# A change to a kernel

A Trainium2 kernel in raw Bass. Each change is traced through the code before it is run; then its result is given, and at the end why.

## The reference

~~~python
import numpy as np
import jax
import jax.numpy as jnp
def _softmax(x, axis=-1):
    return jax.nn.softmax(x, axis=axis)
def _gelu(x):
    return jax.nn.gelu(x, approximate=True)
def _silu(x):
    return jax.nn.silu(x)
def _sigmoid(x):
    return jax.nn.sigmoid(x)
def _layernorm(x, axis=-1, eps=1e-05):
    m = jnp.mean(x, axis=axis, keepdims=True)
    v = jnp.var(x, axis=axis, keepdims=True)
    return (x - m) / jnp.sqrt(v + eps)
def _scatter_add(tgt, idx, src, axis=0):
    return tgt.at[idx].add(src)
def _segment_sum(src, seg, n):
    return jax.ops.segment_sum(src, seg, n)
kernel_name = 'mk_adj_resnorm_d1_adj_r2_49085e'
def setup_inputs(seed: int=0):
    np.random.seed(seed)
    _w = jnp.asarray
    def _rec_inputs():
        import jax
        import jax.numpy as jnp
        _gk = jax.random.key(seed)
        x = -0.0006008 + 1.001 * jax.random.normal(jax.random.fold_in(_gk, 1), (8192, 128), jnp.float32)
        _a = jax.random.bernoulli(jax.random.fold_in(_gk, 2), 0.000976562, (8192, 8192))
        _a = jnp.logical_or(_a, jnp.eye(8192, dtype=bool))
        _af = _a.astype(jnp.float32)
        _af = _af * jax.random.uniform(jax.random.fold_in(_gk, 3), (8192, 8192), jnp.float32, 0.05, 1)
        adj = _af
        return (x, adj)
    x, adj = _rec_inputs()
    def _L0_gnn_setup():
        import jax, jax.numpy as jnp
        import numpy as np
        N = 5000
        F = 128
        key = jax.random.key(seed)
        k1, k2 = jax.random.split(key)
        x = jax.random.normal(k1, (N, F), dtype=jnp.float32)
        A = jax.random.uniform(k2, (N, N), dtype=jnp.float32)
        W = jnp.ones((F,), dtype=jnp.float32)
        return {'input': x, 'A': A, 'W': W}
    _L0_gnn_all = _L0_gnn_setup()
    _L0_gnn_in = {k: v for k, v in _L0_gnn_all.items() if k in ('W',)}
    del _L0_gnn_all
    return {'x': x, 'adj': adj, 'L0_gnn_W': _L0_gnn_in['W']}
def reference(x, adj, L0_gnn_W):
    import jax
    import jax.numpy as jnp
    def _L0_gnn_ref(input, A, W):
        import jax, jax.numpy as jnp
        import numpy as np
        N = 5000
        F = 128
        hidden = input * W
        return A @ hidden
    x = _layernorm(x + _L0_gnn_ref(x, adj, L0_gnn_W), axis=-1)
    return x
_drawn_inputs = setup_inputs
def setup_inputs(seed=0):
    import zlib
    import numpy as np
    out = dict(_drawn_inputs(seed))
    spreads = {'L0_gnn_W': (1.0, 0.2)}
    factors = {}
    for name, (base, spread) in spreads.items():
        noise = np.random.default_rng([zlib.crc32(name.encode()), seed]).standard_normal(out[name].shape)
        drawn = base * np.exp(spread * noise) if base else spread * noise
        out[name] = jnp.asarray(drawn.astype(out[name].dtype))
    for name, factor in factors.items():
        out[name] = (out[name] * factor).astype(out[name].dtype)
    return out
~~~

## The kernel

This version passes the check below.

~~~python
from contextlib import ExitStack
import concourse.bass as bass
from concourse import mybir
F32 = mybir.dt.float32
F32R = mybir.dt.float32r
ALU = mybir.AluOpType
ACT = mybir.ActivationFunctionType
P = 128
ROWS = 512
CHUNKS = 4
RING = 4
EPS = 1e-5
COPY_AFTER = 3
TURN_AFTER = 1
STATS_AFTER = 6
SQRT_AFTER = 8
NORM_AFTER = 10
STORE_AFTER = 15
def resnorm_program(nc, x, adj, w, ident, out):
    _, NC, F = x.shape
    TILES = adj.shape[0]
    TPG = NC // CHUNKS
    GROUPS = TILES // TPG
    BLOCKS = ROWS // P
    LAPS = TPG // RING
    assert F == P and TPG % RING == 0 and GROUPS * ROWS == NC * P
    with ExitStack() as ctx:
        def sb(name, shape, dt=F32):
            return ctx.enter_context(nc.sbuf_tensor(name, shape, dt))
        def sem(name):
            return ctx.enter_context(nc.semaphore(name))
        x_sb = sb("x_sb", [P, NC, F])
        h_hi = sb("h_hi", [P, NC, F], F32R)
        h_lo = sb("h_lo", [P, NC, F], F32R)
        h_full = sb("h_full", [P, 2, CHUNKS, F])
        w_sb = sb("w_sb", [P, F])
        ident_sb = sb("ident_sb", [P, P])
        raw = sb("raw", [P, RING, CHUNKS, ROWS])
        a_hi = sb("a_hi", [P, RING, CHUNKS, ROWS], F32R)
        a_lo = sb("a_lo", [P, RING, CHUNKS, ROWS], F32R)
        yT = sb("yT", [P, ROWS])
        z = sb("z", [P, BLOCKS, F])
        stats = sb("stats", [P, BLOCKS, 6])
        mean = sb("mean", [P, BLOCKS])
        gap = sb("gap", [P, BLOCKS])
        within = sb("within", [P, BLOCKS])
        var = sb("var", [P, BLOCKS])
        root = sb("root", [P, BLOCKS])
        rstd0 = sb("rstd0", [P, BLOCKS])
        newton = sb("newton", [P, BLOCKS])
        rstd = sb("rstd", [P, BLOCKS])
        o_sb = sb("o_sb", [P, BLOCKS, F])
        sums = ctx.enter_context(nc.psum_tensor("sums", [P, 2, ROWS], F32))
        turned = ctx.enter_context(nc.psum_tensor("turned", [P, BLOCKS, F], F32))
        consts_loaded = sem("consts_loaded")
        x_loaded = [sem(f"x_loaded{i}") for i in range(2)]
        tile_loaded = [sem(f"tile_loaded{s}") for s in range(RING)]
        h_made = sem("h_made")
        h_hi_made = sem("h_hi_made")
        h_lo_made = sem("h_lo_made")
        hi_made = sem("hi_made")
        lo_made = sem("lo_made")
        tile_used = sem("tile_used")
        sums_copied = sem("sums_copied")
        sums_turned = sem("sums_turned")
        z_made = sem("z_made")
        vec_step = sem("vec_step")
        var_made = sem("var_made")
        root_made = sem("root_made")
        rows_made = sem("rows_made")
        rows_stored = sem("rows_stored")
        STATS_STEPS = 1 + BLOCKS + 6
        VEC_STEPS = STATS_STEPS + 5
        block = ctx.enter_context(nc.Block())
        @block.sync
        def _(sp):
            def load(g, k):
                slot = k % RING
                sp.dma_start(raw[:, slot], adj[g * TPG + k]).then_inc(tile_loaded[slot], 16)
            def store(g):
                sp.wait_ge(rows_made, (g + 1) * BLOCKS)
                sp.dma_start(out[g], o_sb[:, :, :]).then_inc(rows_stored, 16)
            sp.dma_start(w_sb[:, :], w[:, :].to_broadcast([P, F])).then_inc(consts_loaded, 16)
            sp.dma_start(ident_sb[:, :], ident).then_inc(consts_loaded, 16)
            for k in range(TPG):
                cs = slice(k * CHUNKS, (k + 1) * CHUNKS)
                if k >= 2:
                    sp.wait_ge(h_made, k - 1)
                sp.dma_start(x_sb[:, cs], x[:, cs]).then_inc(x_loaded[k % 2], 16)
                if k >= RING:
                    sp.wait_ge(lo_made, k - RING + 1)
                load(0, k)
            with sp.Fori(1, GROUPS) as g:
                for k in range(TPG):
                    sp.wait_ge(lo_made, g * TPG + (k - RING + 1))
                    load(g, k)
                store(g - 1)
            store(GROUPS - 1)
            sp.wait_ge(rows_stored, 16 * GROUPS)
        @block.scalar
        def _(act):
            def split_tile(g, k):
                slot = k % RING
                act.wait_ge(tile_loaded[slot], (g * LAPS + (k // RING + 1)) * 16)
                if not (isinstance(g, int) and g == 0 and k < RING):
                    act.wait_ge(tile_used, g * TPG + (k - RING + 1))
                act.activation(a_hi[:, slot], raw[:, slot], ACT.Copy).then_inc(hi_made, 1)
            def copy_sums(g, bank):
                act.wait_ge(tile_used, (g + 1) * TPG)
                act.activation(yT[:, :], sums[:, bank], ACT.Copy).then_inc(sums_copied, 1)
            def take_root(g):
                act.wait_ge(var_made, g + 1)
                act.activation(root[:, :], var[:, :], ACT.Sqrt).then_inc(root_made, 1)
            for k in range(TPG):
                cs = slice(k * CHUNKS, (k + 1) * CHUNKS)
                act.wait_ge(h_made, k + 1)
                act.activation(h_hi[:, cs], h_full[:, k % 2], ACT.Copy).then_inc(h_hi_made, 1)
                split_tile(0, k)
            with act.Fori(1, GROUPS) as g:
                for k in range(TPG):
                    split_tile(g, k)
                    if k == COPY_AFTER:
                        copy_sums(g - 1, (g - 1) % 2)
                    if k == SQRT_AFTER:
                        take_root(g - 1)
            copy_sums(GROUPS - 1, (GROUPS - 1) % 2)
            take_root(GROUPS - 1)
        @block.gpsimd
        def _(pool):
            for k in range(TPG):
                cs = slice(k * CHUNKS, (k + 1) * CHUNKS)
                pool.wait_ge(h_hi_made, k + 1)
                pool.tensor_tensor(h_lo[:, cs], h_full[:, k % 2], h_hi[:, cs].bitcast(F32),
                                   ALU.subtract).then_inc(h_lo_made, 1)
        @block.vector
        def _(vec):
            def split_tile(g, k):
                slot = k % RING
                vec.wait_ge(hi_made, g * TPG + (k + 1))
                vec.tensor_tensor(a_lo[:, slot], raw[:, slot], a_hi[:, slot].bitcast(F32),
                                  ALU.subtract).then_inc(lo_made, 1)
            def residual_and_stats(g):
                done = g * VEC_STEPS
                vec.wait_ge(sums_turned, g + 1)
                vec.tensor_tensor(z[:, :, :], turned[:, :, :], x_sb[:, bass.ds(g * BLOCKS, BLOCKS)],
                                  ALU.add).then_inc(vec_step, 1)
                vec.wait_ge(vec_step, done + 1)
                for b in range(BLOCKS):
                    vec.bn_stats(stats[:, b], z[:, b]).then_inc(vec_step, 1)
                vec.wait_ge(vec_step, done + (1 + BLOCKS))
                vec.tensor_tensor(mean[:, :], stats[:, :, 1], stats[:, :, 4], ALU.add).then_inc(vec_step, 1)
                vec.tensor_tensor(gap[:, :], stats[:, :, 1], stats[:, :, 4], ALU.subtract).then_inc(vec_step, 1)
                vec.tensor_tensor(within[:, :], stats[:, :, 2], stats[:, :, 5], ALU.add).then_inc(vec_step, 1)
                vec.wait_ge(vec_step, done + (4 + BLOCKS))
                vec.tensor_scalar(mean[:, :], mean[:, :], 0.5, None, ALU.mult).then_inc(vec_step, 1)
                vec.tensor_tensor(gap[:, :], gap[:, :], gap[:, :], ALU.mult).then_inc(vec_step, 1)
                vec.tensor_scalar(within[:, :], within[:, :], 1.0 / F, EPS, ALU.mult, ALU.add)\
                   .then_inc(vec_step, 1)
                vec.wait_ge(vec_step, done + (7 + BLOCKS))
                vec.scalar_tensor_tensor(out=var[:, :], in0=gap[:, :], scalar=0.25, in1=within[:, :],
                                         op0=ALU.mult, op1=ALU.add).then_inc(var_made, 1)
            def normalise(g):
                done = g * VEC_STEPS + STATS_STEPS
                vec.wait_ge(root_made, g + 1)
                vec.reciprocal(rstd0[:, :], root[:, :]).then_inc(vec_step, 1)
                vec.wait_ge(vec_step, done + 1)
                vec.tensor_tensor(newton[:, :], rstd0[:, :], rstd0[:, :], ALU.mult).then_inc(vec_step, 1)
                vec.wait_ge(vec_step, done + 2)
                vec.tensor_tensor(newton[:, :], newton[:, :], var[:, :], ALU.mult).then_inc(vec_step, 1)
                vec.wait_ge(vec_step, done + 3)
                vec.tensor_scalar(newton[:, :], newton[:, :], -0.5, 1.5, ALU.mult, ALU.add)\
                   .then_inc(vec_step, 1)
                vec.wait_ge(vec_step, done + 4)
                vec.tensor_tensor(rstd[:, :], rstd0[:, :], newton[:, :], ALU.mult).then_inc(vec_step, 1)
                vec.wait_ge(vec_step, done + 5)
                if not (isinstance(g, int) and g == 0):
                    vec.wait_ge(rows_stored, g * 16)
                for b in range(BLOCKS):
                    vec.tensor_scalar(o_sb[:, b], z[:, b], mean[:, b:b + 1], rstd[:, b:b + 1],
                                      ALU.subtract, ALU.mult).then_inc(rows_made, 1)
            def hidden(k):
                cs = slice(k * CHUNKS, (k + 1) * CHUNKS)
                vec.wait_ge(x_loaded[k % 2], 16 * (k // 2 + 1))
                if k >= 2:
                    vec.wait_ge(h_lo_made, k - 1)
                vec.tensor_tensor(h_full[:, k % 2], x_sb[:, cs],
                                  w_sb[:, :].unsqueeze(1).to_broadcast([P, CHUNKS, F]),
                                  ALU.mult).then_inc(h_made, 1)
            vec.wait_ge(consts_loaded, 32)
            hidden(0)
            for k in range(TPG):
                if k + 1 < TPG:
                    hidden(k + 1)
                split_tile(0, k)
            with vec.Fori(1, GROUPS) as g:
                for k in range(TPG):
                    split_tile(g, k)
                    if k == STATS_AFTER:
                        residual_and_stats(g - 1)
                    if k == NORM_AFTER:
                        normalise(g - 1)
            residual_and_stats(GROUPS - 1)
            normalise(GROUPS - 1)
        @block.tensor
        def _(pe):
            def products(g, k, bank):
                slot = k % RING
                pe.wait_ge(hi_made, g * TPG + (k + 1))
                for c in range(CHUNKS):
                    pe.matmul(sums[:, bank], h_hi[:, k * CHUNKS + c], a_hi[:, slot, c],
                              start=(k == 0 and c == 0), stop=False)
                    pe.matmul(sums[:, bank], h_lo[:, k * CHUNKS + c], a_hi[:, slot, c],
                              start=False, stop=False)
                pe.wait_ge(lo_made, g * TPG + (k + 1))
                for c in range(CHUNKS):
                    mm = pe.matmul(sums[:, bank], h_hi[:, k * CHUNKS + c], a_lo[:, slot, c],
                                   start=False, stop=(k == TPG - 1 and c == CHUNKS - 1))
                mm.then_inc(tile_used, 1)
            def turn(g):
                pe.wait_ge(sums_copied, g + 1)
                for b in range(BLOCKS):
                    t = pe.transpose(turned[:, b], yT[:, b * P:(b + 1) * P], ident_sb[:, :])
                t.then_inc(sums_turned, 1)
            for k in range(TPG):
                pe.wait_ge(h_lo_made, k + 1)
                products(0, k, 0)
            pe.wait_ge(consts_loaded, 32)
            with pe.Fori(1, GROUPS) as g:
                for k in range(TPG):
                    products(g, k, g % 2)
                    if k == TURN_AFTER:
                        turn(g - 1)
            turn(GROUPS - 1)
def kernel(x, adj, L0_gnn_W):
    import numpy as np
    import concourse.bacc as bacc
    from concourse.bass_utils import run_bass_kernel_spmd
    n, f = x.shape
    groups, chunks = n // ROWS, n // P
    arrays = {
        "x_l": np.ascontiguousarray(np.asarray(x).reshape(chunks, P, f).transpose(1, 0, 2)),
        "adj_l": np.ascontiguousarray(
            np.asarray(adj).reshape(groups, ROWS, chunks // CHUNKS, CHUNKS, P).transpose(0, 2, 4, 3, 1)
        ).reshape(groups * chunks // CHUNKS, P, CHUNKS, ROWS),
        "w_l": np.asarray(L0_gnn_W).reshape(1, f),
        "ident_l": np.eye(P, dtype=np.float32),
    }
    nc = bacc.Bacc("TRN2", target_bir_lowering=False, num_devices=1)
    aps = [nc.dram_tensor(name, a.shape, F32, kind="ExternalInput").ap() for name, a in arrays.items()]
    out = nc.dram_tensor("out_l", [groups, P, ROWS // P, f], F32, kind="ExternalOutput").ap()
    resnorm_program(nc, *aps, out)
    r = run_bass_kernel_spmd(nc, [arrays], core_ids=[0])
    return r.results[0]["out_l"].transpose(0, 2, 1, 3).reshape(n, f)
~~~

## The check

Each version is built for the chip and then run in the instruction-level simulator with its race detector on. The run must end, and the outputs must be finite and agree with the reference within bounds. A version can fail by a data race, a semaphore race, a deadlock, NaN or inf, wrong values, a read of memory that it has not written, or a refusal by the build. The simulator fills memory that was never written with NaN and refuses most reads of bytes that still belong to an earlier tile.

## Change 1, to the kernel above

~~~diff
--- before.py
+++ after.py
@@ -30,8 +30,8 @@
         def sem(name):
             return ctx.enter_context(nc.semaphore(name))
         x_sb = sb("x_sb", [P, NC, F])
-        h_hi = sb("h_hi", [P, NC, F], F32R)
-        h_lo = sb("h_lo", [P, NC, F], F32R)
+        h_hi = sb("h_hi", [P, NC, F])
+        h_lo = sb("h_lo", [P, NC, F])
         h_full = sb("h_full", [P, 2, CHUNKS, F])
         w_sb = sb("w_sb", [P, F])
         ident_sb = sb("ident_sb", [P, P])
@@ -89,10 +89,12 @@
                 sp.dma_start(x_sb[:, cs], x[:, cs]).then_inc(x_loaded[k % 2], 16)
                 if k >= RING:
                     sp.wait_ge(lo_made, k - RING + 1)
+                    sp.wait_ge(tile_used, k - RING + 1)
                 load(0, k)
             with sp.Fori(1, GROUPS) as g:
                 for k in range(TPG):
                     sp.wait_ge(lo_made, g * TPG + (k - RING + 1))
+                    sp.wait_ge(tile_used, g * TPG + (k - RING + 1))
                     load(g, k)
                 store(g - 1)
             store(GROUPS - 1)
@@ -207,14 +209,10 @@
                 slot = k % RING
                 pe.wait_ge(hi_made, g * TPG + (k + 1))
                 for c in range(CHUNKS):
-                    pe.matmul(sums[:, bank], h_hi[:, k * CHUNKS + c], a_hi[:, slot, c],
-                              start=(k == 0 and c == 0), stop=False)
-                    pe.matmul(sums[:, bank], h_lo[:, k * CHUNKS + c], a_hi[:, slot, c],
-                              start=False, stop=False)
+                    pe.wait_ge(lo_made, g * TPG + (k + 1)) if c==0 else None
+                    mm = pe.matmul(sums[:, bank], h_hi[:, k * CHUNKS + c], raw[:, slot, c],
+                              start=(k == 0 and c == 0), stop=(k == TPG - 1 and c == CHUNKS - 1))
                 pe.wait_ge(lo_made, g * TPG + (k + 1))
-                for c in range(CHUNKS):
-                    mm = pe.matmul(sums[:, bank], h_hi[:, k * CHUNKS + c], a_lo[:, slot, c],
-                                   start=False, stop=(k == TPG - 1 and c == CHUNKS - 1))
                 mm.then_inc(tile_used, 1)
             def turn(g):
                 pe.wait_ge(sums_copied, g + 1)
~~~

### Trace

1. The hunks in order.
   - Hunk 1: `h_hi` and `h_lo` change from F32R to F32, with shape [128, 64, 128] kept.
   - Hunk 2, prologue of the sync queue: for `k >= RING`, `sp.wait_ge(tile_used, k - RING + 1)` is added before `load(0, k)`. It guards `raw`.
   - Hunk 2, loop: `sp.wait_ge(tile_used, g * TPG + (k - RING + 1))` is added before `load(g, k)`.
   - Hunk 3: the eleven-row product section becomes one matmul per chunk, `h_hi` times `raw[:, slot, c]`. The `h_lo` and `a_lo` products go. A wait on `lo_made` is placed at c == 0, and the later one is kept. `mm` is now bound in the only loop.

2. Constants. x is 8192 by 128, so NC = 64, TPG = 16, GROUPS = 16, BLOCKS = 4, LAPS = 4. `adj_l` has 256 tiles. Both types hold 4 bytes per element, so the SBUF size is unchanged.

3. Legality of the new matmul. The stationary operand is `h_hi[:, k*4+c]`, [128,128] F32 in SBUF. The moving operand is `raw[:, slot, c]`, [128,512] F32 in SBUF, and the output is `sums[:, bank]`, 512 fp32 = 2 KiB, one bank. The Trainium skill's TensorE page allows 128×512 moving for all dtypes and requires fp32 accumulation in PSUM. Do the two operands differ in type? Hunk 1 makes the stationary one F32 and `raw` defaults to F32, so they agree. The transpose already takes F32 operands `yT` and `ident_sb`. `h_hi[:, cs].bitcast(F32)` on an F32 tensor keeps the same width and shape. The statement `pe.wait_ge(...) if c==0 else None` is ordinary Python on a static c and issues one wait.

4. Arithmetic. The scalar engine writes `h_hi` from `h_full` with Copy into F32, so no reduced-precision rounding is requested. Does dropping `h_lo` lose a residue? gpsimd now subtracts a copy from its source and gets 0, so the missing term carries nothing. Does dropping `a_lo` lose one? The product reads `raw` itself, not `a_hi`, so the full adjacency value enters. The sum over 16 tiles and 4 chunks covers 64 chunks of 128 rows, the same contraction as before. No term is lost or doubled.

5. Accumulation flags. For k = 0, c = 0 `start` is true and clears the bank's bits; the other 63 matmuls of the group have `start` false. `stop` is true only at k = 15, c = 3. Group g uses bank g % 2, group g+1 the other. Nothing else starts a group in that bank meanwhile: `turned` is [128, 4, 128] F32, 2 KiB, a separate tensor occupying a bank's worth. The chain stays whole.

6. Who fills `raw` before the PE reads it? The PE has no wait on `tile_loaded`. It does wait `hi_made >= g*16+k+1`; ACT makes that increment after `act.wait_ge(tile_loaded[slot], (g * LAPS + (k // RING + 1)) * 16)`. Tile (0,0): tile_loaded[0] at 16, hi_made 1. Tile (3,6): slot 2, wait (12+2)*16 = 224, the 14th load of that slot, and 3*4+1 laps plus one is 14. Tile (15,15): slot 3, (60+4)*16 = 1024, hi_made 256. Only full multiples of 16 are awaited. Could another load of the same slot lend early increments? The next load of the slot waits for `lo_made` of the present tile, which follows ACT's wait, so at most one load per slot is in flight.

7. When may `raw` be overwritten? This is the new hazard. For tile 4 (k = 4, slot 0), SP waits lo_made 1 and tile_used 1. `mm.then_inc(tile_used, 1)` sits on the last matmul of tile 0, c = 3. The Trainium skill's PSUM page says matmuls start and complete in program order, so c = 0..2 are finished too. Loop, g = 1, k = 0: the wait is 13, meaning tiles 0..12 used; the load replaces tile 12 in slot 0. Last, g = 15, k = 15: wait 252, tile 251 used, slot 3. 251 % 4 = 3 agrees. The other readers are covered: DVE's read by lo_made, and ACT's earlier read by hi_made, on which DVE waited.

8. Readers of `h_hi`. The prologue keeps `pe.wait_ge(h_lo_made, k + 1)`; that count follows `h_hi_made >= k + 1` on gpsimd, so the ACT write has landed. In later groups `h_hi` is never written again. `h_lo` is written and unread, which harms nothing.

9. The removed products also served as readers behind `tile_used`. ACT overwrites `a_hi` slot after tile_used = t-3 for tile t. Its sole reader is now DVE. Is that read still ordered? The PE waits `lo_made >= t-3` before the matmuls whose last one increments tile_used, so DVE's read of tile t-4 is complete. The retained lo_made waits close this. `a_lo` has only DVE writes; DVE reaches tile t after hi_made t+1, whose producer waited tile_used t-3, after lo_made t-3. The old write is finished.

10. Can the new SP waits close a cycle? Prologue k = 4: SP has issued x loads 0..4 and tiles 0..3. tile_used 1 needs h_lo_made 1, hi_made 1 and lo_made 1. DVE's `split_tile(0, 0)` follows `hidden(1)`, needing x chunk 1 only; ACT's first split needs no tile_used. It is met. For k = 15, the target is tile 11: DVE does `hidden(12)` before split 11, and SP already issued x chunk 15. It is met.

11. Loop, g = 1. The PE stops after tile 17 at `turn(0)` on sums_copied 1. ACT makes that after `split_tile(1, 3)`, tile 19, which needs tile_used 16 and the load of tile 19. SP asks tile_used 16 for that load, and tiles 0..15 precede the turn. So ACT proceeds, waits tile_used 16 for the copy, and the PE resumes. DVE stops after split 6 on sums_turned 1, which follows without needing lo_made of tile 23. DVE's normalise after k = 10 needs root_made, made after ACT's k = 8. Tile 24's split in ACT needs tile_used 21, so PE tiles up to 20, whose lo values DVE made before its stop. SP's `store(0)` waits rows_made 4 only after all loads of the group, as before. No cycle appears.

12. PSUM sharing. Group 2 reuses bank 0 at tile 32; `turn(0)` already waited sums_copied 1, so ACT's read has ended. `turn(1)` rewrites `turned` after tile 33; the PE had waited lo_made 24 at tile 23, issued by DVE after `residual_and_stats(0)` and its `vec.wait_ge(vec_step, done + 1)` on the z add. The read is over. This argument rests on the lo_made wait, which survives. `yT` is rewritten after tile_used 32, behind the earlier transposes in PE order.

13. Weighing. No buffer, bank or count is left open. The riskiest new access is the PE's read of `raw[:, slot, c]` against the next DMA into that slot; `sp.wait_ge(tile_used, g * TPG + (k - RING + 1))` and its prologue twin close it. The values should be at least as exact as before. The forecast is that the version passes; some doubt remains over builder checks on F32 operands at this width.

Verdict before the run: it passes the check (chance of passing: 93 in 100).

### Result

The version passed the check.

## Why change 1 passed

A near version failed with a data race:

~~~text
RaceCondition: Single-core race (core 0)
WRITE(raw) without proper synchronization with prior op READ(raw) which is DVE instruction #27, but this WRITE is only synchronized with DVE instructions through #26. The current op is SDMA packets on HWDGE queue of SP (qSPDynamicHW) engines 0,1,2,3,4,5,6,7,8,9,10,11,12,13,14,15 (#34 on engine 0).
Prior Instruction I-569 : DVE TensorTensor wait:S[hi_made]>=13 out=[dt.float32r@a_lo_set:[[8192, 128], [1, 2048]]] in=[dt.float32@raw_set:[[8192, 128], [1, 2048]], dt.float32@a_hi_set:[[8192, 128], [1, 2048]]] op=AluOpType.subtract  update:S[lo_made]++1
[cut]
~~~

From that version to this one:

~~~diff
--- before.py
+++ after.py
@@ -89,8 +89,10 @@
                 sp.dma_start(x_sb[:, cs], x[:, cs]).then_inc(x_loaded[k % 2], 16)
                 if k >= RING:
+                    sp.wait_ge(lo_made, k - RING + 1)
                     sp.wait_ge(tile_used, k - RING + 1)
                 load(0, k)
             with sp.Fori(1, GROUPS) as g:
                 for k in range(TPG):
+                    sp.wait_ge(lo_made, g * TPG + (k - RING + 1))
                     sp.wait_ge(tile_used, g * TPG + (k - RING + 1))
                     load(g, k)
@@ -208,4 +210,5 @@
                 pe.wait_ge(hi_made, g * TPG + (k + 1))
                 for c in range(CHUNKS):
+                    pe.wait_ge(lo_made, g * TPG + (k + 1)) if c==0 else None
                     mm = pe.matmul(sums[:, bank], h_hi[:, k * CHUNKS + c], raw[:, slot, c],
                               start=(k == 0 and c == 0), stop=(k == TPG - 1 and c == CHUNKS - 1))
~~~

The easiest place to break is the reload of a `raw` slot: SP overwrites it while ACT, DVE and now PE read it. The rule, from the code and the message, is that the reload must be ordered after every reader.

The near version lacked `sp.wait_ge(lo_made, ...)` and the `c==0` wait. Its remaining `pe.wait_ge(lo_made, g * TPG + (k + 1))` stands after the matmul loop, while `mm.then_inc(tile_used, 1)` attaches to the matmul issued before that wait. So `tile_used` 13 proved only that PE had passed its wait for `lo_made` 12. The message names the unprotected reader: I-569, `wait:S[hi_made]>=13`, which is DVE's subtraction for tile 12 in slot 0. The write is likely the load of tile 16, at g = 1, k = 0; the message does not give its loop indices.

Here SP waits for `lo_made` 13 as well as `tile_used` 13, which covers DVE and PE. ACT's read is covered because DVE waited on `hi_made`. The `c==0` wait also puts DVE's read before the matmuls, so `tile_used` implies it too. Either added wait would order this pair; each alone was not run. In the kernel before the change, SP's `lo_made` wait guarded `raw`, and PE did not read it.

On a chip. No chip run of this version is shown, and a pass in the simulator leaves that open.

The trace in hindsight. The forecast was right. Step 7 decided it: for tile 16 it counts 13 on `tile_used` and gives DVE's read to `lo_made`. Step 9 is false in "The retained lo_made waits close this": the retained PE wait follows `mm`, so it cannot gate the `tile_used` increment of the same tile. The added `c==0` wait gates it; SP's `lo_made` wait before the load that ACT awaits also orders that reuse of `a_hi`. The pass settles step 13's doubt about builder checks on F32 operands.

To carry over. When a matmul is made to read a raw ring buffer, check that the reload waits for every reader. A wait placed after the matmul whose completion raises the semaphore does not make that semaphore cover what the wait covers.
